# A change to a kernel

A Trainium2 kernel in raw Bass. Each change is traced through the code before it is run; then its result is given, and at the end why.

## The inputs

The reference program's inputs, by name, type and shape:

~~~text
x: float32 [8, 256, 128]
ctx_1024: float32 [8, 256, 128]
L0_attn_W_dkv: float32 [128, 32]
L0_attn_W_uk: float32 [32, 512]
L0_attn_W_uv: float32 [32, 512]
L0_attn_W_dq: float32 [128, 64]
L0_attn_W_uq: float32 [64, 512]
L0_attn_W_qr: float32 [64, 256]
L0_attn_W_kr: float32 [128, 32]
L0_attn_W_out: float32 [512, 128]
L0_attn_idx_wq: float32 [128, 256]
L0_attn_idx_wk: float32 [128, 64]
L0_attn_idx_w: float32 [4]
L0_attn_raw_delta: float32 [16]
L0_ffn_gate_w: float32 [8, 128]
L0_ffn_w1: float32 [8, 128, 512]
L0_ffn_b1: float32 [8, 512]
L0_ffn_w2: float32 [8, 512, 128]
L0_ffn_b2: float32 [8, 128]
~~~

## The kernel

This version passes the check below. Parts that the changes do not touch are left out, as marked.

~~~python
from contextlib import ExitStack
import numpy as np
import concourse.bass as bass
from concourse import mybir
from concourse.mybir import EngineType
ALU = mybir.AluOpType
ACT = mybir.ActivationFunctionType
F32 = mybir.dt.float32
BF16 = mybir.dt.bfloat16
U32 = mybir.dt.uint32
F32R = mybir.dt.float32r
I32 = mybir.dt.int32
AX = mybir.AxisListType.X
NB, L, DM = 8, 256, 128
NH, CKV, DR, DH, CQ = 8, 32, 32, 64, 64
WIN, FAR = 64, 32
NIH = 4
RH, RD = 16, 8
NE, FF = 8, 512
TQ = 16
NT = L // TQ
T0 = WIN // TQ
SLOTS = TQ * FAR
SW = 96 + 4 * FAR
SCALE = (DH + DR) ** -0.5
EPS = 1e-5
TAKEN = -3.4e38
# ... lines 28 to 33 stand in the diff
GROUP_OF = [next(g for g, (b, _) in enumerate(GROUPS) if n in b) for n in range(NB)]
FIRST_TILE = [sum(n for _, n in GROUPS[:g]) for g in range(len(GROUPS))]
ALONE = 3
NX, NW, NO, NG = 4, 4, 3, 2
W2_AT, B2_AT = FF + FF // 128, 2 * FF + FF // 128
WB = B2_AT + DM
MOST = 16
TILE_SLOTS = (0, 2, 4, 5, 8, 10, 13, 15, 17)
LIST_SLOT, FIRST_SLOT = 2, 6
def plan():
    at, free = {}, [(step, s) for step in range(2, NB) for s in TILE_SLOTS] + [(NB, s) for s in range(NS + 4)]
    for g, (batches, most) in enumerate(GROUPS[:-1]):
        for k in range(-2, most + 1):
            here = next(p for p in free if p >= (batches[-1] + 2, FIRST_SLOT if batches[-1] + 2 < NB else 4))
            free.remove(here)
            at[here] = (g, k)
    ends = {g: here for here, (g, k) in at.items()}
    gather, first, second = {}, {}, {}
    for n in range(NB):
        g = GROUP_OF[n]
        if g in ends and ends[g][0] < NB or g == 2:
            step, s = ends[g]
            s += 2 + 4 * (n - GROUPS[g][0][0])
            for table, late in ((gather, 0), (first, 3), (second, 4)):
                table[step + (s + late) // NS, (s + late) % NS] = n
    return at, gather, first, second
TILE_AT, GATHER_AT, SUM_AT, NORM_AT = plan()
def constants():
    c = {}
    p = np.arange(128)
    c["ident"] = np.eye(128)
    c["key_no"] = np.stack([p, p % 64, 128 + p % 64], 1)
    def cut(t, n):
        s = np.arange(n)[None, :]
        return np.where(s <= t - WIN, 3e38, np.where(s > t, -1e30 * (1 + s / 256.0), -3e38))
# ... lines 69 to 76 left out
    two = lambda a, b: np.stack([a, b], 3).reshape(128, -1)
    co, si = np.cos(ang) * fac, np.sin(ang) * fac
    c["cos2"], c["sin2"] = two(co, co), two(si, si)
    c["ssin2"], c["scos2"] = two(-si, si), two(-co, co)
# ... lines 81 to 92 left out
    def table(f, sc, d):
# ... lines 94 to 96 left out
    for n, sc, d in (("q", scale, dec), ("k", 1 / scale, 1 / dec)):
        c["cos_" + n] = table(np.cos, sc, d).reshape(128, 256)
        c["sin_" + n] = (table(np.sin, sc, d) * sign).reshape(128, 256)
# ... lines 100 to 104 left out
    for par in range(2):
        r = np.arange(96)[None, :]
        near = (r > 16 * par + q[:, None]) & (r <= 16 * par + 64 + q[:, None])
        far = np.arange(128)[None, :] // FAR == q[:, None] % 4
        c[f"hide{par}"] = np.where(np.concatenate([near, far], 1), 0, -1e30)
# ... lines 110 to 117 left out
    def __init__(self, sem, per, lead=0):
        self.sem, self.per, self.lead = sem, per, lead
    def at(self, n, k):
        return (n + self.lead) * self.per + k
class Own:
    def __init__(self, eng, sig):
        self.eng, self.sig, self.n, self.k = eng, sig, 0, 0
    def batch(self, s, n):
        self.n = n
        if s < 0:
            assert self.k in (0, self.sig.per), (self.sig.sem.name, self.k, self.sig.per)
            self.k = 0
# ... lines 130 to 138 left out
class Inst:
    def __init__(self, n, par, half):
        self.n, self.par, self.half = n, par, half
        self.first, self.last = (isinstance(n, int) and n == k for k in (0, NB - 1))
# ... lines 143 to 147 left out
def build(nc, io, out):
    ctx = ExitStack()
    with ctx:
# ... lines 151 to 156 left out
        at = 0
# ... lines 158 to 197 left out
        ia, ib = sb("ia", [128, FAR], U32), sb("ib", [64, FAR], U32)
# ... lines 199 to 204 left out
        ktab = sb("ktab", [128, 2, 96])
        kdn = sb("kdn", [128, 2, 128])
        ktop, krest = sb("ktop", [128, 192]), sb("krest", [128, 192])
        kspl = sb("kspl", [128, 2, 2, 96], F32R)
        kstk = sb("kstk", [128, 2, 2, 96], F32R)
        high = sb("high", [128, 1], U32)
# ... lines 211 to 237 left out
        v8, i8, f8 = sb("v8", [128, NB, 2, 8]), sb("i8", [128, 2, 8], U32), sb("f8", [128, 2, 8])
        hm, hot = sb("hm", [128, 2, 2, 2, NE]), sb("hot", [128, 2, NE], BF16)
        before, ones = sb("before", [128, 128], BF16), sb("ones", [128, 128], BF16)
        taken, place = sb("taken", [128, NE]), sb("place", [128, 2, 2, NE])
        qq, qs, slot = sb("qq", [128, 4, NE]), sb("qs", [128, 4]), sb("slot", [128, NB, 4], U32)
# ... lines 243 to 273 left out
        a_free = sig("a_free", 15, 2)
# ... lines 275 to 280 left out
        g_kv, g_q = sig("g_kv", 1, 1), sig("g_q", 2, 1)
        g_spl, g_top = sig("g_spl", 5, 1), sig("g_top", 1, 1)
        o_ready = sig("o_ready", 6, 2)
        g_full = sig("g_full", 12, 2)
# ... lines 285 to 303 left out
        c_av = sig("c_av", 2, 2)
        c_ret = sig("c_ret", 2, 1)
        r_full = sig("r_full", 2, 1)
        r_lg, r_ex, r_m, r_place = (sig(n, 1, 1) for n in ("r_lg", "r_ex", "r_m", "r_place"))
        own_vd, own_vf, own_ad = sig("own_vd", 12, 1), sig("own_vf", 6, 1), sig("own_ad", 1, 1)
        f_st, f_rs = sig("f_st", 1, 1), sig("f_rs", 1, 1)
        f_sum, f_root, f_ln, own_gf = sig("f_sum", 1), sig("f_root", 1), sig("f_ln", 2), sig("own_gf", 2)
        d_clear, d_sent = sig("d_clear", 0), sig("d_sent", 64)
        own_vl = sig("own_vl", 5)
        l_slot, own_vs = sig("l_slot", 1), sig("own_vs", 3)
        l_row = sig("l_row", 1)
        d_xs = [sig(f"d_xs{k}", 16) for k in range(NX)]
        d_ys = [sig(f"d_ys{k}", 16) for k in range(NO)]
        d_g = [sig(f"d_g{k}", 64) for k in range(NG)]
        d_wt = [sig(f"d_wt{k}", 16) for k in range(NW)]
        t_flip, t_xt, t_first, t_h, t_second, t_out = (
            sig(n, 1) for n in ("t_flip", "t_xt", "t_first", "t_h", "t_second", "t_out"))
        def tile_no(g, k):
            return FIRST_TILE[g] + k
        def first_bank(g, t):
            return bH if g < ALONE else (bH, bG)[t % 2]
        def program(stage_a, stage_b, stage_c, stage_d, tile_list, tile, collect, summed, normed):
            listed = {GROUPS[g][0][-1] + 2: g for g in range(len(GROUPS) - 1)}
            for step in range(-2, NB + 1):
                def batch(k):
                    n = step + k
                    return Inst(n, n % 2, n // 2) if 0 <= n < NB else None
                for s in range(NS):
                    def run(f, at_, k, lead):
                        for own, i in ((at_ + lead, batch(k)), (at_ + lead - NS, batch(k + 1))):
                            if i is not None and own >= 0:
                                if own == 0:
                                    f(-1, i)
                                f(own, i)
# ... lines 338 to 352 stand in the diff
                    part(1)
                    if (step, s) in GATHER_AT:
                        collect(GATHER_AT[step, s])
                    if (step, s) in SUM_AT:
                        summed(SUM_AT[step, s])
                    if (step, s) in NORM_AT:
                        normed(NORM_AT[step, s])
            for s in range(NS, NS + 4):
                if (NB, s) in TILE_AT:
                    tile(*TILE_AT[NB, s], 0)
                    tile(*TILE_AT[NB, s], 1)
            g = len(GROUPS) - 1
            tile_list(g)
            late = [n for n in range(NB) if n not in GATHER_AT.values()]
            for n in late[:NG]:
                collect(n)
            for k in range(-2, GROUPS[g][1] + 1):
                tile(g, k, 0)
                tile(g, k, 1)
                if k in (2, 5):
                    summed(late[k // 3])
                if k in (4, 7):
                    normed(late[k // 3 - 1])
            for n in late[NG:]:
                collect(n)
                summed(n)
                normed(n)
        block = ctx.enter_context(nc.Block())
        @block.sync
        def _(sp):
            for s_ in d_put + d_out:
                sp.sem_inc(s_.sem, s_.per * s_.lead)
            def load(group, count, pairs):
                for dst, src in pairs:
                    sp.dma_start(dst, src).then_inc(group.sem, 16)
                assert 16 * len(pairs) == count
            at_ = cat["ident"]
            raw = io["raw_delta"].rearrange("(o n) -> o n", o=1)
            load(d_delta, DELTA, (
                (dl[:, 0, 0:16], raw.broadcast_to([128, 16])),
                (dl[:, 0, 16:17], raw.rearrange("o (n k) -> o n k", k=1).broadcast_to([8, 16, 1])),
            ))
            load(d_weights, WEIGHTS, (
                (cst[:, at_[0]:at_[1]], con_dram[:, at_[0]:at_[1]]), (wuq[:, :], io["W_uq"]), (wuk[:, :], io["W_uk"]),
                (wuv[:, :], io["W_uv"]), (wdq[:, :], io["W_dq"]), (gate[:, :], io["gate_w"]),
            ))
            load(d_out_weights, OUT_WEIGHTS, (
                (wqr[:, :], io["W_qr"]), (wout[:, :, :], io["W_out"].rearrange("(c p) n -> p c n", p=128)),
            ))
            sp.dma_start(xn[:, 0, :, :], io["x"][0].rearrange("(t p) d -> p t d", p=128)).then_inc(d_x[0].sem, 16)
            load(d_late, LATE, (
                (iwq[:, :], io["idx_wq"]), (iwk[:, 0:64], io["idx_wk"]), (iwk[:, 64:128], io["idx_wk"]),
                (wkv[:, 0:32], io["W_dkv"]), (wkv[:, 32:64], io["W_kr"]),
            ))
            load(d_tables, TABLES, (
                (cst[:, at_[1]:], con_dram[:, at_[1]:]),
                (idxw[:, :], io["idx_w"].rearrange("(o n) -> o n", o=1).broadcast_to([128, NIH])),
            ))
            def stage_a(s, i):
                if s == 2 and not i.last:
                    q = 1 - i.par
                    sp.wait_ge(a_full.sem, a_full.at(i.n - 1, 1))
                    sp.dma_start(xn[:, q, :, :], io["x"][i.n + 1].rearrange("(t p) d -> p t d", p=128)).then_inc(d_x[q].sem, 16)
                if s == 13:
                    row = slots_dram[i.par]
                    put = row[0:128 * FAR].rearrange("(p j) -> p j", j=FAR)
                    sp.wait_ge(a_slot.sem, a_slot.at(i.n, 2))
                    sp.dma_start(put, ja[:, :]).then_inc(d_put[i.par].sem, 16)
                    put = row[128 * FAR:].rearrange("(p j) -> p j", j=FAR)
                    sp.dma_start(put, jb[:, :]).then_inc(d_put[i.par].sem, 16)
                    sp.wait_ge(d_put[i.par].sem, d_put[i.par].at(i.half, 32))
                    sp.wait_ge(o_ready.sem, o_ready.at(i.n - 1, 6))
                    sp.dma_start(sidx[:, :], row.rearrange("(o n) -> o n", o=1).broadcast_to([128, (L - WIN) * FAR])).then_inc(d_idx[i.par].sem, 16)
            def stage_b(s, i):
                if s == 2:
# ... lines 428 to 434 stand in the diff
                            m = min(4, n - r)
                            sp.dma_start(xs_dram[g][128 * r:128 * (r + m), :].rearrange("(p r) d -> p (r d)", p=128),
                                         zt[:, 0:128 * m]).then_inc(d_clear.sem, 16)
            def stage_c(s, i):
                pass
            def stage_d(s, i):
                pass
            experts = {}
            def load_rows(g, k):
                t = tile_no(g, k)
                if t >= NX:
                    sp.wait_ge(t_flip.sem, t_flip.at(t - NX, 1))
                sp.dma_start(xs[:, t % NX, :], xs_dram[g][128 * k:128 * k + 128, :]).then_inc(d_xs[t % NX].sem, 16)
            def load_weights(g, k):
                t = tile_no(g, k)
                if k % 4 == 0:
                    for m, v in enumerate(four(nc, EngineType.SP, lrow[:, g, :], k, NE - 1)):
                        experts[g, k + m] = v
                if t >= NW:
                    sp.wait_ge(t_out.sem, t_out.at(t - NW, 1))
                sp.dma_start(wt[:, t % NW, :], io["experts"][bass.ds(experts[g, k], 1), :, :].rearrange("o p c -> p (o c)")).then_inc(d_wt[t % NW].sem, 16)
            def store(g, k):
                t = tile_no(g, k)
                sp.wait_ge(t_out.sem, t_out.at(t, 1))
                sp.dma_start(ys_dram[g][128 * k:128 * k + 128, :], ot[:, t % NO, :]).then_inc(d_ys[t % NO].sem, 16)
            def tile_list(g):
                sp.wait_ge(l_row.sem, l_row.at(g, 1))
                for k in range(NW - 1):
                    load_weights(g, k)
                sp.wait_ge(d_sent.sem, d_sent.at(GROUPS[g][0][-1], 64))
                for k in range(NX):
                    load_rows(g, k)
            def tile(g, k, q):
                n = GROUPS[g][1]
                if q == 0:
                    if k >= 0 and k + NW - 1 < n:
                        load_weights(g, k + NW - 1)
                    if k >= 0 and k + NX < n:
                        load_rows(g, k + NX)
                    if 0 <= k - 1 < n:
                        store(g, k - 1)
            def collect(n):
                pass
            def summed(n):
                pass
            def normed(n):
                sp.wait_ge(f_ln.sem, f_ln.at(n, 2))
                sp.dma_start(out[n].rearrange("(t p) d -> p t d", p=128), acc[:, n % 2, :, :]).then_inc(d_out[n % 2].sem, 16)
            program(stage_a, stage_b, stage_c, stage_d, tile_list, tile, collect, summed, normed)
            for s_ in d_out:
                sp.wait_ge(s_.sem, s_.at(NB // 2 - 1, 16))
        @block.gpsimd
        def _(pool):
            for s_ in (own_ga, g_kv, g_q, g_spl, own_gc, r_k, r_q, r_v):
                pool.sem_inc(s_.sem, s_.per * s_.lead)
            nc.gpsimd.memset(kdn[:, :, 32:96], 0.0).then_inc(s_zero.sem, 1)
            nc.gpsimd.memset(cnm[:, :, :, :], 0.0).then_inc(s_zero.sem, 1)
            nc.gpsimd.memset(high[:, :], 0xFFFFF000).then_inc(s_zero.sem, 1)
            nc.gpsimd.memset(zt, 0.0).then_inc(s_zero.sem, 1)
            pool.wait_ge(s_zero.sem, 4)
            pool.wait_ge(s_rot.sem, 2)
            TT = nc.gpsimd.tensor_tensor
            oa = Own(pool, own_ga)
            oc = Own(pool, own_gc)
# ... lines 499 to 504 stand in the diff
                    pool.wait_ge(g_spl.sem, g_spl.at(i.n - 1, 5))
                    a = oa.did(TT(ktab[:, :, 32:64], kr[:, :, :], ka[:, :, :], ALU.add))
                    b = oa.did(TT(ktab[:, :, 64:80], kr[:, :, 16:32], ka[:, :, 16:32], ALU.add))
                    b = oa.did(TT(ktab[:, :, 80:96], kr[:, :, 0:16], ka[:, :, 0:16], ALU.add))
                    c = oa.did(nc.gpsimd.tensor_copy(kdn[:, :, 0:32], ktab[:, :, 0:32]))
                    oa.wait(b)
                    d = oa.did(TT(kg1[:, :, :], ktab[:, :, 32:64], rot_c[:, 2, :, :], ALU.mult))
# ... lines 512 to 519 stand in the diff
                    oa.wait(a)
                    n4 = hv(pr[:, t, :])
                    pool.wait_ge(g_q.sem, g_q.at(i.n, t))
                    for kind in range(2):
                        if kind == 1:
                            oa.wait(oa.k)
                        c4 = hv(rot_c[:, kind, t, :]).broadcast_to([128, NH, 2, 16])
                        s4 = hv(rot_s[:, kind, t, :]).broadcast_to([128, NH, 2, 16])
                        a = oa.did(TT(hv(g1[:, :]), n4, c4, ALU.mult))
                        for h in range(2):
                            b = oa.did(TT(hv(g2[:, :])[:, :, h, :], n4[:, :, 1 - h, :], s4[:, :, h, :], ALU.mult))
                        oa.wait(b)
                        u, v = (g[:, :].rearrange("p (h d) -> p h d", d=32) for g in (g1, g2))
                        if kind == 0:
                            oa.did(TT(qn[:, t, :, 32:64], u, v, ALU.add))
# ... lines 535 to 555 stand in the diff
                cs, sn = (C(n).rearrange("p (t c) -> p t c", t=2) for n in (cos, sin))
                pairs = lambda ap: ap.rearrange("p t (c e) -> p t c e", e=2)
                oc.did(TT(t1[:, :, :], src, cs, ALU.mult))
                oc_last = None
                TT(pairs(t2[:, :, :])[:, :, :, 0], pairs(src)[:, :, :, 1], pairs(sn)[:, :, :, 0], ALU.mult)
                oc_last = oc.did(TT(pairs(t2[:, :, :])[:, :, :, 1], pairs(src)[:, :, :, 0], pairs(sn)[:, :, :, 1], ALU.mult))
                oc.wait(oc_last)
                TT(dst, t1[:, :, :], t2[:, :, :], ALU.add).then_inc(done.sem, 1)
            def stage_c(s, i):
                oc.batch(s, i.n)
                if s == 0:
                    pool.wait_ge(d_cx[i.par].sem, d_cx[i.par].at(i.half, 32))
                    pool.wait_ge(c_full.sem, c_full.at(i.n - 1, 3))
                    pool.wait_ge(r_q.sem, r_q.at(i.n - 1, 1))
                    rotate(rkn[:, :, :], cn[:, i.par, :, :], "cos_k", "sin_k", r1, r2, r_k)
                    pool.wait_ge(c_av.sem, c_av.at(i.n - 1, 2))
                    pool.sem_inc(s_pass.sem, 1)
                    heads = lambda ap: ap.rearrange("p t (g v e) -> p t g v e", v=4, e=RD)
                    for v in range(4):
                        nc.gpsimd.tensor_copy(heads(cnm[:, :, v, :])[:, :, :, v, :],
                                              heads(cn[:, i.par, :, :])[:, :, :, v, :]).then_inc(r_v.sem, 1)
                if s == 3:
                    pool.wait_ge(c_x1.sem, c_x1.at(i.n, 1))
                    pool.wait_ge(r_k.sem, r_k.at(i.n, 1))
                    rotate(rqn[:, :, :], x1[:, :, :], "cos_q", "sin_q", r1, r2, r_q)
            def stage_d(s, i):
                pass
            def collect(n):
                g = GROUP_OF[n]
                if n >= NG:
                    pool.wait_ge(f_st.sem, f_st.at(n - NG, 1))
                if n == GROUPS[g][0][0]:
                    done = FIRST_TILE[g] + GROUPS[g][1]
                    for k in range(NO):
                        pool.wait_ge(d_ys[k].sem, 16 * ((done - k + NO - 1) // NO))
# ... lines 591 to 609 left out
            def summed(n):
# ... lines 611 to 613 left out
                os_.batch(-1, n)
                a = acc[:, p, :, :]
                rows = gb[:, n % NG, :, :].rearrange("p (r t) d -> p r t d", r=2)
                gates = v8[:, n, :, 0:2].rearrange("p t (r o) -> p r t o", o=1).broadcast_to([128, 2, 2, DM])
# ... lines 618 to 620 left out
            def normed(n):
                p = n % 2
                pool.wait_ge(f_root.sem, f_root.at(n, 1))
                for t in range(2):
                    nc.gpsimd.tensor_scalar(acc[:, p, t, :], acc[:, p, t, :], fmv[:, t, 0:1], fln[:, 5, t:t + 1],
                                            ALU.subtract, ALU.mult).then_inc(f_ln.sem, 1)
            program(stage_a, stage_b, stage_c, stage_d, tile_list, tile, collect, summed, normed)
            assert (oa.k, oc.k) == (own_ga.per, own_gc.per), ("own_ga", oa.k, own_ga.per)
        @block.tensor
        def _(pe):
            for s_ in (a_full, g_full, s_full, m_full, c_full, c_av, r_full):
# ... lines 632 to 677 left out
            def stage_a(s, i):
                p = i.par
                def bank(u):
                    if u >= 2:
                        pe.wait_ge(a_free.sem, a_free.at(i.n, u - 1))
                    else:
                        pe.wait_ge(a_free.sem, a_free.at(i.n - 1, 14 + u))
# ... lines 685 to 693 left out
                if s == 1:
                    w = bank(1)
                    pe.wait_ge(a_free.sem, a_free.at(i.n, 1))
# ... lines 697 to 703 left out
                if s == 3:
                    pe.wait_ge(a_free.sem, a_free.at(i.n, 3))
# ... lines 706 to 734 left out
                if s == 9:
                    w = bank(10)
                    pe.wait_ge(g_kv.sem, g_kv.at(i.n, 1))
# ... lines 738 to 748 left out
            def gather(i, tile):
                p, g = i.par, tile - T0
                if tile % 2 == 0:
                    pe.wait_ge(o_ready.sem, o_ready.at(i.n, g // 2 + 1))
                if g == 0:
                    pe.wait_ge(g_spl.sem, g_spl.at(i.n, 5))
# ... lines 755 to 757 left out
                if pair == 1:
                    products = [(kstk[:, p, 0, :], 0)]
                else:
                    products = [(kspl[:, p, part, :], 0) for part in range(2)]
                if pair >= 4:
                    products.append((kstk[:, p, 1, :], 1))
                for n, (table, kt) in enumerate(products):
                    last = MM(w[0:96, :], table, oh[:, pair % 2, kt, SLOTS * (tile % 2):SLOTS * (tile % 2) + SLOTS],
                              start=(n == 0), stop=(n == len(products) - 1))
                last.then_inc(g_full.sem, 1)
            def scores(i, tile):
                p, g = i.par, tile - T0
# ... lines 770 to 777 left out
                    return
                k0 = 32 * ((tile - T0) // 2)
                MM(bS[:, o:o + 96], q, kd[:, p, k0:k0 + 96], start=True, stop=True, skip_group_check=True)
                pe.wait_ge(g_out.sem, g_out.at(i.n, g + 1))
                for c in range(4):
                    last = MM(bS[32 * c:32 * c + 32, o + 96:o + SW], qall[0:96, p, 128 * tile + 32 * c:128 * tile + 32 * c + 32],
                              gs[:, g % 2, 128 * c:128 * c + 128], start=True, stop=True, skip_group_check=True)
                last.then_inc(s_full.sem, 1)
            def far_latents(i, tile):
                g = tile - T0
                for c in range(4):
                    o = LATENT + 32 * c
                    flip(bM[:, o:o + 32], gs[0:32, g % 2, 128 * c:128 * c + 128], 32)
            def turn(i, tile):
                pe.wait_ge(s_nrm.sem, s_nrm.at(i.n, tile + 1))
                w = ppn[:, tile % 2, :]
                if tile < T0:
                    return flip(bM[0:96, 0:128], w[:, 0:96], 128)
                flip(bM[:, 0:128], w[:, 0:128], 128)
                return flip(bM[:, 128:256], w[:, 96:SW], 128)
            def weigh(i, tile):
                g, p = tile - T0, i.par
                near = ckw[:, p, 0 if g < 0 else g // 2, :]
                for j in range(2):
                    last = MM(bM[32 * j:32 * j + 32, WEIGHED:WEIGHED + 64], near,
                              pts[0:96, 0:128].rearrange("p (q a b) -> p b a q", a=4, b=2)[:, j, :, :],
                              start=True, stop=True, skip_group_check=True)
                for c in range(4) if g >= 0 else ():
                    for j in range(2):
                        last = MM(bM[32 * j:32 * j + 32, WEIGHED:WEIGHED + 64].rearrange("p (a q) -> p a q", a=4)[:, :, 4 * c:4 * c + 4],
                                  vgs[:, g % 2, 32 * c:32 * c + 32],
                                  pts[:, 128 + 32 * c:160 + 32 * c].rearrange("p (q a b) -> p b a q", a=4, b=2)[:, j, :, :],
                                  start=False, stop=True, skip_group_check=True)
                return last
# ... lines 812 to 819 stand in the diff
                    if T0 <= s + 1 < NT:
                        gather(i, s + 1)
                    return
                if s > int(s) + 0.25:
                    return
                s = int(s)
                if 1 <= s <= NT + 1:
                    pe.wait_ge(m_out.sem, m_out.at(i.n, s - 1))
                    pe.sem_inc(s_pass.sem, 1)
                    if 2 <= s:
                        last = weigh(i, s - 2)
                    if T0 <= s < NT:
                        far_latents(i, s)
                    if s <= NT:
                        last = turn(i, s - 1)
                    last.then_inc(m_full.sem, 1)
            def stage_c(s, i):
                p = i.par
                def emptied(use, n=i.n):
                    u = C_AT[use]
                    f = c_freeA if C_BY[u] == "A" else c_freeV
                    pe.wait_ge(f.sem, f.at(n, C_BY[:u + 1].count(C_BY[u])))
                def bank(use):
                    u = C_AT[use]
                    emptied(C_USES[u - 1][0], i.n if u >= 1 else i.n - 1)
                    return bC
                full = lambda ins: ins.then_inc(c_full.sem, 1)
                if s == 0:
                    w = bank("out")
                    pe.wait_ge(m_out.sem, m_out.at(i.n, 17))
                    for t in range(2):
                        for h in range(4):
                            last = MM(w[:, 128 * t:128 * t + 128], ots[:, h, 128 * t:128 * t + 128], wvo[:, h, :],
                                      start=(h == 0), stop=(h == 3))
# ... lines 854 to 883 left out
                if s in (4.5, 9):
                    t = s // 9
                    w = bank(f"queries{int(t)}")
# ... lines 887 to 973 left out
            program(stage_a, stage_b, stage_c, stage_d, tile_list, tile, collect, summed, normed)
        @block.scalar
        def _(act):
            for s_ in (a_free, a_soft, own_aa, s_exp, m_out, c_freeA, c_ret, ln_rs, own_ac, r_ex, own_ad, f_rs):
# ... lines 978 to 1006 left out
            def stage_a(s, i):
                p = i.par
                full = lambda u: act.wait_ge(a_full.sem, a_full.at(i.n, u + 1))
                free = lambda ins: ins.then_inc(a_free.sem, 1)
                ring = lambda u: bW[(u + p) % 2]
                oa.batch(s, i.n)
# ... lines 1013 to 1044 left out
                if s == 6:
# ... lines 1046 to 1048 left out
                    act.wait_ge(g_spl.sem, g_spl.at(i.n, 0))
                    copy(ktab[:, :, 0:32], kv[:, :, 0:32])
# ... lines 1051 to 1058 left out
                if s == 9:
                    full(10)
                    copy(kd[:, p, :], ring(10)[:, 0:256]).then_inc(a_free.sem, 1)
# ... lines 1062 to 1068 left out
            def stage_b(s, i):
                p = i.par
# ... lines 1071 to 1102 left out
            def stage_c(s, i):
                full = lambda use: act.wait_ge(c_full.sem, c_full.at(i.n, C_AT[use] + 1))
                free = lambda ins: ins.then_inc(c_freeA.sem, 1)
                oc.batch(s, i.n)
# ... lines 1107 to 1152 left out
            def summed(n):
                act.wait_ge(f_st.sem, f_st.at(n, 1))
                od.batch(-1, n)
# ... lines 1156 to 1159 left out
            program(stage_a, stage_b, stage_c, stage_d, tile_list, tile, collect, summed, normed)
            assert oa.k == own_aa.per and oc.k == own_ac.per, (oa.k, oc.k)
        @block.vector
        def _(dve):
            for s_ in (own_va, g_top, r_ks, r_qs, top_a, top_b, a_slot, o_ready, g_out, s_max, s_rec, s_nrm, c_freeV, ln_st, own_vc,
# ... lines 1165 to 1183 left out
            cd, sd = (dl[:, k:k + 1, 0:16].broadcast_to([128, 12, 16]) for k in (0, 1))
# ... lines 1185 to 1189 left out
            link(TT(rc, rc, rt, ALU.subtract))
# ... lines 1191 to 1200 left out
            nc.vector.tensor_copy(before[:, :], C("before"))
# ... lines 1202 to 1207 left out
            flat = lambda ap: ap.rearrange("p t c -> p (t c)")
            twice = lambda x: x[:, :, :].rearrange("p t (g o d) -> p (t g) o d", g=4, o=1).broadcast_to([128, 8, 2, 32])
            def split(top, rest, x, done, first):
                mask = high[:, 0:1].rearrange("p (a b c) -> p a b c", a=1, b=1) if len(x.shape) == 4 else high[:, 0:1]
                TT(top.bitcast(U32), x.bitcast(U32), mask.broadcast_to(list(x.shape)), ALU.bitwise_and).then_inc(done.sem, 1)
                dve.wait_ge(done.sem, first)
                TT(rest, x, top, ALU.subtract).then_inc(done.sem, 1)
            def weighted(raw, dst, cut, n):
                k = ov.did(TS(dst, raw[:, 0, :], idxw[0:n, 0:1], None, ALU.mult))
                for h in range(1, NIH):
                    ov.wait(k)
                    k = ov.did(STT(dst, raw[:, h, :], idxw[0:n, h:h + 1], dst, ALU.mult, ALU.add))
                ov.wait(k)
                ov.did(TT(dst, dst, cut, ALU.min))
            def top(i, k, sig_, s_, v, idx):
                r, what = k // 3, k % 3
                if k == 0:
                    dve.wait_ge(own_va.sem, own_va.at(i.n, 5 if sig_ is top_a else 10))
                else:
                    dve.wait_ge(sig_.sem, sig_.at(i.n, k))
                settled()
                v8_, i8_ = v[:, 8 * r:8 * r + 8], idx[:, 8 * r:8 * r + 8]
                if what == 0:
                    ins = nc.vector.max(v8_, s_)
                elif what == 1:
                    ins = nc.vector.max_index(i8_, v8_, s_)
                else:
                    ins = nc.vector.match_replace(s_, v8_, s_, TAKEN)
                ins.then_inc(sig_.sem, 1)
            def stage_a(s, i):
                ov.batch(s, i.n)
                if s == 4:
                    dve.wait_ge(a_free.sem, a_free.at(i.n, 5))
                    weighted(ra, sa[:, :], C("cut_a"), 128)
# ... lines 1242 to 1252 stand in the diff
                        top(i, ka_, top_a, sa[:, :], va, ia)
                    if 0 <= kb_ < 11:
                        top(i, kb_, top_b, sbb[:, :], vb, ib)
                if s == 12:
                    dve.wait_ge(d_put[1 - i.par].sem, d_put[1 - i.par].at(i.half - 1 + i.par, 32))
                    dve.wait_ge(top_a.sem, top_a.at(i.n, 11))
# ... lines 1259 to 1264 stand in the diff
                    return
                if s in (1.25, 3.25, 5.25, 7.25, 9.25, 11.25):
                    s = int(s)
                    c = s // 2
                    if c == 0:
                        dve.wait_ge(d_idx[p].sem, d_idx[p].at(i.half, 16))
                    dve.wait_ge(g_full.sem, g_full.at(i.n, 2 * c - 2))
                    src = sidx[:, 2 * SLOTS * c:2 * SLOTS * (c + 1)]
                    keys = 1 if c == 1 else 0
                    last = TS(oh[:, c % 2, 0, :], src, C("key_no")[:, keys:keys + 1], None, ALU.is_equal)
                    if c >= 4:
                        last = TS(oh[:, c % 2, 1, :], src, C("key_no")[:, 2:3], None, ALU.is_equal)
                    last.then_inc(o_ready.sem, 1)
                    return
                if s == int(s) + 0.75 and s < NT:
                    t = int(s)
                    w = 96 if t < T0 else SW
                    dve.wait_ge(s_exp.sem, s_exp.at(i.n, t + 1))
                    nc.vector.reciprocal(rls[:, t % 2:t % 2 + 1], lsum[:, t % 2:t % 2 + 1]).then_inc(s_rec.sem, 1)
                    dve.wait_ge(m_full.sem, m_full.at(i.n, max(0, t - 1)))
                    dve.wait_ge(s_rec.sem, s_rec.at(i.n, t + 1))
                    TS(ppn[:, t % 2, 0:w], pp[:, t % 2, 0:w], rls[:, t % 2:t % 2 + 1], None,
                       ALU.mult).then_inc(s_nrm.sem, 1)
                if s != int(s):
                    return
                if s < NT:
                    dve.wait_ge(s_full.sem, s_full.at(i.n, s + 1))
                    if s < T0:
                        nc.vector.tensor_reduce(nmx[:, s % 2:s % 2 + 1], bS[:, 0:96], AX, ALU.max,
                                                negate=True).then_inc(s_max.sem, 1)
                    else:
                        dve.wait_ge(s_nrm.sem, s_nrm.at(i.n, s - 1))
                        nc.vector.tensor_tensor_reduce(pp[:, s % 2, :], bS[:, 0:SW], C(f"hide{s % 2}"), -1.0, 3e38, ALU.add, ALU.min,
                                                       accum_out=nmx[:, s % 2:s % 2 + 1]).then_inc(s_max.sem, 1)
                if T0 <= s + 1 < NT:
                    g = s + 1 - T0
                    dve.wait_ge(m_full.sem, m_full.at(i.n, s - 1))
                    dve.wait_ge(g_full.sem, g_full.at(i.n, g + 1))
                    TT(gs[:, g % 2, :].rearrange("p (t j) -> p t j", j=FAR),
                       bG[0:96, :].rearrange("p (t j) -> p t j", j=FAR),
                       rank_t[:, :].rearrange("p (o j) -> p o j", o=1).broadcast_to([96, TQ, FAR]),
                       ALU.mult).then_inc(g_out.sem, 1)
            def moments(own, y, stats, m, ln, done):
                for t in range(2):
                    k = own.did(nc.vector.bn_stats(stats[:, t, :], y[:, t, :]))
                own.wait(k)
                settled()
                for t in range(2):
                    k = own.did(nc.vector.bn_aggr(m[:, t, :], stats[:, t, :]))
                own.wait(k)
                TS(ln[:, 0, :], m[:, :, 1], EPS, None, ALU.add).then_inc(done.sem, 1)
            def root(own, ln, done):
                own.wait(own.did(STT(ln[:, 3, :], ln[:, 2, :], -0.5, ln[:, 0, :], ALU.mult, ALU.mult)))
                own.wait(own.did(TT(ln[:, 4, :], ln[:, 3, :], ln[:, 2, :], ALU.mult)))
                STT(ln[:, 5, :], ln[:, 4, :], 1.5, ln[:, 2, :], ALU.add, ALU.mult).then_inc(done.sem, 1)
            def normalise(own, i, k, x, y, m, ln, done):
                root(own, ln, ln_root)
                dve.wait_ge(ln_root.sem, ln_root.at(i.n, k))
                own.did(TS(x[:, 0, :], y[:, 0, :], m[:, 0, 0:1], ln[:, 5, 0:1], ALU.subtract, ALU.mult))
                TS(x[:, 1, :], y[:, 1, :], m[:, 1, 0:1], ln[:, 5, 1:2], ALU.subtract, ALU.mult).then_inc(done.sem, 1)
            def stage_c(s, i):
                p = i.par
# ... lines 1327 to 1329 left out
                two = lambda ap: ap.rearrange("p (t c) -> p t c", t=2)
                oc.batch(s, i.n)
                if s == 0:
                    full("out")
                    dve.wait_ge(d_cx[p].sem, d_cx[p].at(i.half, 32))
                    free(TT(y[:, :, :], two(bC[:, 0:256]), xr[:, p, :, :], ALU.add))
# ... lines 1336 to 1353 left out
                if s in SCORES_AT:
# ... lines 1355 to 1357 left out
                    free(TT(sm[:, u % 4, :].rearrange("p (v c) -> p v c", v=4), bC[:, :].rearrange("p (v c) -> p v c", v=4),
                            C("causal").rearrange("p (o c) -> p o c", o=1).broadcast_to([128, 4, 128]), ALU.mult))
                if s == 14.5:
                    full("retained")
                    dve.wait_ge(c_x1.sem, c_x1.at(i.n, 1))
                    free(TT(y[:, :, :], two(bC[:, 0:256]), x1[:, :, :], ALU.add))
# ... lines 1364 to 1369 left out
            def over_experts(r):
                return mx2[:, r, :].rearrange("p (t o) -> p t o", o=1).broadcast_to([128, 2, NE])
            def router(i):
# ... lines 1373 to 1389 left out
                for r in range(2):
                    k = od.did(TT(hm[:, i.par, r, :, :], C("expert_no").rearrange("p (o e) -> p o e", o=1).broadcast_to([128, 2, NE]),
                                  f8[:, :, r:r + 1].broadcast_to([128, 2, NE]), ALU.is_equal))
                od.wait(k)
                TT(hot[:, :, :], hm[:, i.par, 0, :, :], hm[:, i.par, 1, :, :], ALU.add).then_inc(r_m.sem, 1)
            def stage_d(s, i):
                p = i.par
                od.batch(s, i.n)
                if s == 0:
# ... lines 1399 to 1401 left out
                    TT(lg[:, :, :], bR[:, 0:16].rearrange("p (t e) -> p t e", t=2), over_experts(0), ALU.subtract).then_inc(r_lg.sem, 1)
                if s == 1:
                    router(i)
                if s == 3:
                    dve.wait_ge(r_full.sem, r_full.at(i.n, 2))
                    since = C("nothing") if i.n == GROUPS[GROUP_OF[i.n]][0][0] else taken[:, :]
                    k = od.did(TT(place[:, p, :, :], bR[:, 16:32].rearrange("p (t e) -> p t e", t=2),
                                  since.rearrange("p (o e) -> p o e", o=1).broadcast_to([128, 2, NE]), ALU.add))
# ... lines 1410 to 1412 left out
            def tile_list(g):
                ol.batch(-1, g)
# ... lines 1415 to 1418 left out
                k = ol.did(TT(each(flag[:, 0:n]), taken[:, :].rearrange("p (e o) -> p e o", o=1).broadcast_to([128, NE, n // NE]),
# ... lines 1420 to 1426 left out
                for b in batches:
                    os_.batch(-1, b)
                    base = row0[:, :].rearrange("p (o e) -> p o e", o=1).broadcast_to([128, 2, NE])
                    k = os_.did(TT(place[:, b % 2, :, :], place[:, b % 2, :, :], base, ALU.add))
                    os_.wait(k)
                    k = os_.did(TT(qq[:, :, :].rearrange("p (r t) e -> p r (t e)", r=2),
                                   hm[:, b % 2, :, :, :].rearrange("p r t e -> p r (t e)"),
                                   place[:, b % 2, :, :].rearrange("p (o t) e -> p o (t e)", o=1).broadcast_to([128, 2, 2 * NE]), ALU.mult))
# ... lines 1435 to 1440 left out
                k = ol.did(TT(past[:, :, :], ends_row.broadcast_to([1, MOST, NE]),
# ... lines 1442 to 1464 left out
            def summed(n):
                dve.wait_ge(f_sum.sem, f_sum.at(n, 1))
                of.batch(-1, n)
# ... lines 1468 to 1471 left out
            program(stage_a, stage_b, stage_c, stage_d, tile_list, tile, collect, summed, normed)
# ... lines 1473 to 1478 left out
def kernel(**inputs):
# ... lines 1480 to 1489 left out
    packed = np.ascontiguousarray(np.concatenate([
        w1, b1.reshape(NE, 4, 128).transpose(0, 2, 1),
        w2.reshape(NE, 4, 128, DM).transpose(0, 2, 1, 3).reshape(NE, 128, 4 * DM),
        np.broadcast_to(b2[:, None, :], (NE, 128, DM))], axis=2))
# ... lines 1494 to 1499 left out
~~~

## The check

Each version is built for the chip and then run in the instruction-level simulator with its race detector on. The run must end, and the outputs must be finite and agree with the reference within bounds. A version can fail by a data race, a semaphore race, a deadlock, NaN or inf, wrong values, a read of memory that it has not written, or a refusal by the build. The simulator fills memory that was never written with NaN and refuses most reads of bytes that still belong to an earlier tile.

## Change 1, to the kernel above

~~~diff
--- before.py
+++ after.py
@@ -28,6 +28,10 @@
 NS = 20
 SCORES_AT = (5.5, 6, 7, 8, 9.5, 10.5, 11.5, 12.5)
 LEAD_A, LEAD_C, LEAD_D = 2, 2, 4
+LATE_QUERIES = 14
+CAUGHT_UP = 7
+FIRST_A = {2: ((0, LATE_QUERIES, LATE_QUERIES + 0.5), (1, -1, 0, 0.5, 1, 1.5)), 3: ((1, 2, 2.5, 3, 3.5),), 4: ((1, 4, 4.5),),
+           5: ((1, 5, 5.5, 6, 6.5),), 6: ((1, 7, 7.5, 8, 8.5),)}
 def most_tiles(batches):
     return (2 * len(batches) * L + NE * 127) // 128
 GROUPS = tuple((b, most_tiles(b)) for b in ((0,), (1, 2), (3, 4), (5, 6), (7,)))
@@ -338,15 +342,22 @@
                     def part(q):
                         if (step, s) in TILE_AT:
                             tile(*TILE_AT[step, s], q)
+                    def run_a(at_):
+                        if step == -1 and at_ + LEAD_A >= LATE_QUERIES or step == 0 and at_ < CAUGHT_UP:
+                            return
+                        run(stage_a, at_, 1, LEAD_A)
                     if s == LIST_SLOT and step in listed:
                         tile_list(listed[step])
-                    run(stage_a, s, 1, LEAD_A)
+                    for n, *owns in FIRST_A.get(s, ()) if step == 0 else ():
+                        for own in owns:
+                            stage_a(own, batch(n))
+                    run_a(s)
                     run(stage_c, s, -1, LEAD_C)
                     run(stage_b, s, 0, 0)
                     run(stage_d, s, -2, LEAD_D)
                     part(0)
                     run(stage_b, s + 0.25, 0, 0)
-                    run(stage_a, s + 0.5, 1, LEAD_A)
+                    run_a(s + 0.5)
                     run(stage_c, s + 0.5, -1, LEAD_C)
                     run(stage_d, s + 0.5, -2, LEAD_D)
                     run(stage_b, s + 0.75, 0, 0)
@@ -428,7 +439,7 @@
                     sp.wait_ge(c_av.sem, c_av.at(i.n - 2, 2))
                     sp.dma_start(xr[:, i.par, :, :], io["x"][i.n].rearrange("(t p) d -> p t d", p=128)).then_inc(d_cx[i.par].sem, 16)
                     sp.dma_start(cn[:, i.par, :, :], io["ctx"][i.n].rearrange("(t p) d -> p t d", p=128)).then_inc(d_cx[i.par].sem, 16)
-                if s == 3 and i.first:
+                if s == 3 and i.n == 1:
                     sp.wait_ge(s_zero.sem, 4)
                     for g, (_, n) in enumerate(GROUPS):
                         for r in range(0, n, 4):
@@ -499,6 +510,7 @@
             hv = lambda ap: ap.rearrange("p (h a d) -> p h a d", a=2, d=16)
             def stage_a(s, i):
                 oa.batch(s, i.n)
+                queries = {5: 0, 9: 1} if i.first else {7: 0, 9: 1}
                 if s == 6:
                     pool.wait_ge(a_soft.sem, a_soft.at(i.n, 3))
                     pool.wait_ge(a_full.sem, a_full.at(i.n - 1, 11))
@@ -512,8 +524,23 @@
                     e = oa.did(TT(kg2[:, :, :], ktab[:, :, 64:96], rot_s[:, 2, :, :], ALU.mult))
                     oa.wait(e)
                     TT(kdn[:, :, 96:128], kg1[:, :, :], kg2[:, :, :], ALU.add).then_inc(g_kv.sem, 1)
-                if s in (7, 9):
-                    t = (s - 7) // 2
+                if s == (8 if i.first else 12):
+                    pool.wait_ge(g_kv.sem, g_kv.at(i.n, 1))
+                    pool.wait_ge(g_full.sem, g_full.at(i.n - 2, 12))
+                    table = ktab[:, :, :].rearrange("p t c -> p (t c)")
+                    pool.wait_ge(g_top.sem, g_top.at(i.n, 1))
+                    TT(krest[:, :], table, ktop[:, :], ALU.subtract).then_inc(g_spl.sem, 1)
+                    pool.wait_ge(g_spl.sem, g_spl.at(i.n, 1))
+                    two = lambda ap: ap.rearrange("p (t c) -> p t c", t=2)
+                    nc.gpsimd.tensor_copy(kspl[:, i.par, 0, :], ktop[:, 0:96]).then_inc(g_spl.sem, 1)
+                    nc.gpsimd.tensor_copy(kspl[:, i.par, 1, :], krest[:, 0:96]).then_inc(g_spl.sem, 1)
+                    pool.wait_ge(g_spl.sem, g_spl.at(i.n, 3))
+                    nc.gpsimd.tensor_copy(kstk[0:64, i.par, :, :], two(ktop[0:64, :])).then_inc(g_spl.sem, 1)
+                    pool.wait_ge(g_spl.sem, g_spl.at(i.n, 4))
+                    nc.gpsimd.tensor_copy(kstk[64:128, i.par, :, :], two(krest[0:64, :])).then_inc(g_spl.sem, 1)
+                    pool.wait_ge(g_spl.sem, g_spl.at(i.n, 5))
+                if s in queries:
+                    t = queries[s]
                     pool.wait_ge(a_soft.sem, a_soft.at(i.n, t + 1))
                     pool.wait_ge(a_full.sem, a_full.at(i.n, 0))
                     a = oa.did(TT(pr[:, t, :], pr[:, t, :], pa[:, t, :], ALU.add))
@@ -535,21 +562,6 @@
                             oa.did(TT(qn[:, t, :, 64:96], u, v, ALU.add))
                         else:
                             TT(qn[:, t, :, 96:128], u, v, ALU.add).then_inc(g_q.sem, 1)
-                if s == 11:
-                    pool.wait_ge(g_kv.sem, g_kv.at(i.n, 1))
-                    pool.wait_ge(g_full.sem, g_full.at(i.n - 2, 12))
-                    table = ktab[:, :, :].rearrange("p t c -> p (t c)")
-                    pool.wait_ge(g_top.sem, g_top.at(i.n, 1))
-                    TT(krest[:, :], table, ktop[:, :], ALU.subtract).then_inc(g_spl.sem, 1)
-                    pool.wait_ge(g_spl.sem, g_spl.at(i.n, 1))
-                    two = lambda ap: ap.rearrange("p (t c) -> p t c", t=2)
-                    nc.gpsimd.tensor_copy(kspl[:, i.par, 0, :], ktop[:, 0:96]).then_inc(g_spl.sem, 1)
-                    nc.gpsimd.tensor_copy(kspl[:, i.par, 1, :], krest[:, 0:96]).then_inc(g_spl.sem, 1)
-                    pool.wait_ge(g_spl.sem, g_spl.at(i.n, 3))
-                    nc.gpsimd.tensor_copy(kstk[0:64, i.par, :, :], two(ktop[0:64, :])).then_inc(g_spl.sem, 1)
-                    pool.wait_ge(g_spl.sem, g_spl.at(i.n, 4))
-                    nc.gpsimd.tensor_copy(kstk[64:128, i.par, :, :], two(krest[0:64, :])).then_inc(g_spl.sem, 1)
-                    pool.wait_ge(g_spl.sem, g_spl.at(i.n, 5))
             def stage_b(s, i):
                 pass
             def rotate(dst, src, cos, sin, t1, t2, done):
@@ -812,8 +824,8 @@
             def stage_b(s, i):
                 if s < 0:
                     return
-                if s == 0:
-                    pe.wait_ge(a_free.sem, a_free.at(i.n, 15))
+                if s in (0, 8):
+                    pe.wait_ge(a_free.sem, a_free.at(i.n, 15 if s == 8 else 13))
                 if s == int(s):
                     if s < NT:
                         scores(i, s)
@@ -1242,11 +1254,6 @@
                 if s == 5:
                     dve.wait_ge(a_free.sem, a_free.at(i.n, 7))
                     weighted(rb, sbb[:, :], C("cut_b", 64), 64)
-                if s == 9:
-                    dve.wait_ge(g_kv.sem, g_kv.at(i.n, 1))
-                    dve.wait_ge(g_spl.sem, g_spl.at(i.n - 1, 5))
-                    TT(ktop[:, :].bitcast(U32), ktab[:, :, :].rearrange("p t c -> p (t c)").bitcast(U32), high[:, 0:1].broadcast_to([128, 192]),
-                       ALU.bitwise_and).then_inc(g_top.sem, 1)
                 for d in range(2) if s == int(s) else ():
                     ka_, kb_ = 2 * (s - 5) + d, 2 * (s - 6) + d
                     if 0 <= ka_ < 11:
@@ -1259,6 +1266,11 @@
                     nc.vector.tensor_copy(ja[:, :], ia[:, :]).then_inc(a_slot.sem, 1)
                     dve.wait_ge(top_b.sem, top_b.at(i.n, 11))
                     nc.vector.tensor_copy(jb[:, :], ib[:, :]).then_inc(a_slot.sem, 1)
+                if s == 12:
+                    dve.wait_ge(g_kv.sem, g_kv.at(i.n, 1))
+                    dve.wait_ge(g_spl.sem, g_spl.at(i.n - 1, 5))
+                    TT(ktop[:, :].bitcast(U32), ktab[:, :, :].rearrange("p t c -> p (t c)").bitcast(U32), high[:, 0:1].broadcast_to([128, 192]),
+                       ALU.bitwise_and).then_inc(g_top.sem, 1)
             def stage_b(s, i):
                 p = i.par
                 if s < 0:
~~~

### Trace

1. Hunks in order.
 - Constants: `LATE_QUERIES`, `CAUGHT_UP`, `FIRST_A`, all schedule only.
 - `program`: `run_a` skips stage A calls in steps -1 and 0, and a loop over `FIRST_A` issues them in step 0.
 - SP `stage_b`: the clearing of `xs_dram` from `zt` moves from batch 0 to batch 1 (`d_clear`).
 - Pool `stage_a`: `queries` maps s=5 or 7 to t=0 and s=9 to t=1. The split block (`ktop`, `krest`, `kspl`, `kstk`, `g_spl`) moves from s=11 to s=8 for batch 0 and s=12 for the rest.
 - PE `stage_b`: the wait on `a_free` 15 becomes 13 at s=0 and 15 at s=8.
 - DVE `stage_a`: `ktop` and `g_top` move from s=9 to the end of s=12.

2. Is any stage A call lost or doubled? `run(stage_a, at_, 1, 2)` gives batch step+1 own number at_+2, and batch step+2 own number at_-18.
 - Step -1, at_ 0 to 11.5: batch 0 own 2 to 13.5. From at_=12 it returns, dropping batch 0 from 14 on, and batch 1's -1, 0, 0.5, 1, 1.5 (at_ 18 to 19.5).
 - Step 0, at_ below 7: batch 1 own 2 to 8.5 dropped.
 - `FIRST_A` slot 2 issues batch 0's 14, 14.5 and batch 1's -1 to 1.5. Slot 3 issues 2 to 3.5, slot 4 issues 4 and 4.5, slot 5 issues 5 to 6.5, slot 6 issues 7 to 8.5. Slot 7 resumes at own 9.
 - Batch 2 starts at step 0 slot 18 as before.
 Only batch 0's 15 to 21.5 stay unissued. The printed engines use nothing above 13 (SP s=13, DVE s=12, Pool s=12). The PE and ACT query lines are left out. `Own.batch(-1)` would assert on a short count for operations issued through `Own`.

3. Does batch 1's `f(-1, i)` meet a half-counted `Own`? It comes after batch 0's 14.5 in the same slot. DVE `ov` ends at s=5, and Pool's batch 0 count ends at s=9. The Pool counts in `t` and `kind` are the same sum in another order, so `oa.k` still reaches `per`.

4. The order of calls is common to all engines. Batch 0's 14 now comes after its B calls 0 to 1.75. The old line `pe.wait_ge(a_free.sem, a_free.at(i.n, 15))` at s=0 would then wait for work behind it, and the change replaces it with 13. Can 13 be reached by then? `copy(kd..., ring(10)...)` frees use 10, count 11. Uses 11 to 14 remain. Eight heads by 128 queries is 1024 fp32 columns, two 2 KiB banks per half, so 11 and 12 fit half 0 and 13 and 14 fit half 1. Count 13 is then half 0 finished, in calls before 14. The exact call numbers of these copies are left out; the name `LATE_QUERIES = 14` agrees with the reading.

5. Does any tile below 8 read half 1 of `qall`? `scores` reads `128 * tile + ...`. Each tile is 16 queries by 8 heads, so tiles 0 to 7 cover columns 0 to 1023 and tile 8 begins at 1024, i.e. query 128. At s=7 PE runs `scores(i, 7)` and `gather(i, 8)`; gather reads `kspl`, `kstk` and `oh`, not `qall`. At s=8 the wait for 15 precedes `scores(i, 8)`. The far matmuls sit in the same function, after it.

6. PSUM ring in step 0: batch 0 use 13 needs count 12 and use 14 needs count 13. Batch 1 use 0 takes ring (0+1)%2=1, also use 13's bank ((13+0)%2=1), and waits `a_free.at(0, 14)`. Use 1 waits count 15. Both come from batch 0's own 14 calls, ahead in ACT's order. No overlap on a bank.

7. Pool at batch 0 s=8 waits `g_top.at(0, 1)`, which DVE raises only at own 12. Is there a cycle? DVE calls 8 to 12 in step -1 wait `top_a`, `top_b` (its own), `d_put` (lead) and `g_kv.at(0, 1)`. `g_kv` is raised by Pool's s=6, ahead of s=8. `weighted` needs `a_free` 5 and 7, whose uses precede the queries. Nothing DVE waits for is behind Pool's s=8. PE's later query work waits on Pool's s=9, but DVE does not wait on that work. Pool only stalls.

8. For batches 1 to 7, Pool s=12 and DVE s=12 fall in slot 10, stage A first. DVE calls before it belong to slots up to 9.75, and Pool has already issued everything for those slots. `g_full.at(i.n - 2, 12)` comes from a batch whose stage B ended a step earlier. No cycle here either.

9. Hazards on the split buffers. DVE writes `ktop` after `g_spl.at(n-1, 5)`, so all five earlier readers are done. It reads `ktab` after `g_kv`, whose chain includes `oa.wait(b)`. The next `ktab` writes wait on `g_spl`: ACT on `at(n, 0)`, equal to `at(n-1, 5)`, and Pool on `at(n-1, 5)`. `krest` follows `g_top`. The Trainium skill's GPSIMD reference warns that consecutive Pool instructions are no barrier between cores. `kstk[64:128]` reads `krest[0:64]` across cores, and the moved block keeps its waits at 1, 3 and 4. First consumer: `gather` g=0 at B s=3 waits `g_spl` 5, and own 12 lies in the preceding step.

10. Queries at s=5 for batch 0. `a_soft` 1 comes before `a_soft` 3, which Pool needed at s=6, so it cannot depend on `g_kv`. `g_q.at(0, 0)` is the lead. s=6 uses `kg1`, `kg2`, `ktab`, `kdn`, disjoint by name from `g1`, `g2`. t=1 waits `g_q` 1, raised by the last reader of `g1` and `g2`. Batch 1's rewriting of `pr` and `qn` waits `a_full.at(1, 0)`, i.e. all 15 uses of batch 0, and the last of these are issued in slot 2, before batch 1's s=7 in slot 6.

11. x loads: batch 1's SP s=2 waits `a_full.at(0, 1)` and writes `xn[0]`. That wait and the relative order of A calls are as before. SP s=13 of batch 1 stays in slot 11.

12. The clearing. Batch 1's B s=3 is step 1 slot 3. Batch 0's stage D starts at step 1 slot 16 and tile lists at step 2, so the clears are issued before any row is scattered. The `d_clear` waits are left out; a waiter on its total would still be satisfied. `memset(zt, 0.0)` without a slice hints that `zt` is a view. What it shares is left out. A stage C user from step 0 slot 18 would be a danger, but no printed line shows one.

13. Weighing. The riskiest new access is the early `scores` before half 1 of `qall` is filled, closed by `15 if s == 8 else 13` before tile 8. The Pool stall at s=8 closes because DVE's s=12 needs only `g_kv` from Pool. Residual doubt lies in the left-out query call numbers and the storage behind `zt`. The forecast is a pass.

Verdict before the run: it passes the check (chance of passing: 76 in 100).

### Result

The version passed the check. It also gave the right result on a Trainium2 chip.

## Why change 1 passed

A near version deadlocked:

~~~text
DeadlockException: Deadlock detected!
simulate(): machine quiescent with 7 timeline(s) still parked — deadlock:
  Core 0: DVE waits for PE, PE waits for ACT, ACT waits for DVE.
  Core 0: DVE is stuck at I-10409 (TensorReduce, kernel.py:1305): s_full (Sem139) is 16 and must be >= 17. PE I-2595 (Matmult, kernel.py:789) would add 1, but comes 1 instruction after I-2594, where PE is stuck; 127 more instructions would add to it.
  Core 0: PE is stuck at I-2594 (EventSemaphore, just before kernel.py:789): a_free (Sem124) is 43 and must be >= 45. ACT I-8267 (TensorCopy, kernel.py:1080) would add 1, but comes 5 instructions after I-8259, where ACT is stuck; 106 more instructions would add to it.
[cut]
~~~

From that version to this one:

~~~diff
--- before.py
+++ after.py
@@ -825,6 +825,6 @@
                 if s < 0:
                     return
-                if s == 0:
-                    pe.wait_ge(a_free.sem, a_free.at(i.n, 15))
+                if s in (0, 8):
+                    pe.wait_ge(a_free.sem, a_free.at(i.n, 15 if s == 8 else 13))
                 if s == int(s):
                     if s < NT:
~~~

The easiest break was batch 0. `FIRST_A` slot 2 and `run_a` put its call 14, which carries the last query half, behind stage B calls 0 to 1.75 on every engine. Stage B's first tile must therefore not wait for the whole of stage A.

With `sig("a_free", 15, 2)`, batch 0's count 13 is 30 + 13 = 43 and count 15 is 45. The near version kept `a_free.at(i.n, 15)` at s = 0, and its message says `a_free` is 43 and must be >= 45. DVE's `TensorReduce` waits for `s_full` 17, batch 0's tile 0, whose matmul stands just behind PE's wait. ACT is stuck on DVE five instructions before the `TensorCopy` that would add to `a_free`. The printed part of the message does not name ACT's semaphore; it is likely `s_max`, before the first exponential.

The passing line asks for 13 at s = 0, exactly the 43 reached, and for 15 only at s = 8. That is enough because `scores` reads `128 * tile + ...`: tiles 0 to 7 stay in columns 0 to 1023, and tile 8 starts at 1024. Before the change the 15 at s = 0 was safe, since batch 0's stage A was all issued in earlier steps. The deciding rule is queue order against semaphore counts, from the code and the message.

The trace in hindsight. Steps 4 and 5 decided it.

Step 9, "all five earlier readers": `g_spl` has five increments, but only three of those instructions read `ktop`. Step 9, "reads `krest[0:64]` across cores": both the subtraction and the copy start `krest` at partition 0, so the same cores serve those partitions.

Step 13, "needs only `g_kv` from Pool": DVE also waits `g_spl.at(i.n - 1, 5)`, raised by Pool; for batch 0 Pool's initial lead meets it. Step 7 omits that wait.

Step 4 guessed at left-out copies; the message's 43 confirms count 13 is reached before call 14. Step 12 rested on left-out storage behind `zt` and on left-out `d_clear` waits; the simulator pass with its race detector, and the right chip result, leave no fault shown there.

To carry over. When a schedule change moves a producer's last calls behind the first calls of its consumer, recount each whole-stage wait in the consumer against what is issued before it, and check which columns each early tile reads.
